# A change to a kernel

A Trainium2 kernel in raw Bass. Each change is traced through the code before it is run; then its result is given, and at the end why.

## The inputs

From the reference program:

~~~python
kernel_name = 'mk_decoder_postln_d1_seqx_r8_c2f9c2'
~~~

The reference program's inputs, by name, type and shape:

~~~text
x: float32 [4, 256, 128]
ctx_1024: float32 [4, 512, 128]
mask_1x1xSxS2_bk1: bool [1, 1, 256, 512]
L0_attn_Q: float32 [16, 64, 128]
L0_attn_K: float32 [16, 64, 128]
L0_attn_V: float32 [16, 64, 128]
L0_attn_O: float32 [128, 1024]
L0_xattn_Wq: float32 [128, 128]
L0_xattn_bq: float32 [128]
L0_xattn_Wk: float32 [128, 128]
L0_xattn_bk: float32 [128]
L0_xattn_Wv: float32 [128, 128]
L0_xattn_bv: float32 [128]
L0_xattn_Wo: float32 [128, 128]
L0_xattn_bo: float32 [128]
L0_ffn_norm_weight: float32 [128]
L0_ffn_gate_w: float32 [8, 128]
L0_ffn_w1: float32 [8, 256, 128]
L0_ffn_b1: float32 [8, 256]
L0_ffn_w2: float32 [8, 128, 256]
L0_ffn_b2: float32 [8, 128]
~~~

## The kernel

This version passes the check below. Parts that the changes do not touch are left out, as marked.

~~~python
from contextlib import ExitStack
import concourse.bass as bass
from concourse import mybir
F32 = mybir.dt.float32
BF16 = mybir.dt.bfloat16
U8 = mybir.dt.uint8
U32 = mybir.dt.uint32
I32 = mybir.dt.int32
ALU = mybir.AluOpType
ACT = mybir.ActivationFunctionType
AX = mybir.AxisListType
B, S, D = 4, 256, 128
SK = 512
H, DH = 16, 64
XH, XD = 16, 8
E, F = 8, 256
P = 128
QT = S // P
KT = SK // P
TILES = B * QT
TOK = B * S
NEG_CAUSAL = -1.0e10
NEG_MASK = -1.0e30
# ... lines 24 to 27 left out
PARTS = 3
# ... lines 29 to 31 left out
def wait_alone(eng, passed, sem, value):
    eng.wait_ge(sem, value)
    eng.sem_inc(passed, 1)
class Steps:
    def __init__(self, eng, sem, i=0, per=0, base=0):
        self.eng, self.sem, self.i, self.per, self.base, self.n = eng, sem, i, per, base, 0
# ... lines 38 to 47 left out
ROW_LEAD, ROWS_A_STEP, OUT_STEP = 2, 3, 3
# ... lines 49 to 56 left out
        self.rows = XH // self.heads * QT
        self.k0, self.width = tiles[0] * P, self.n * P
# ... lines 59 to 64 left out
def build(nc, x, ctx_in, mask, aQ, aK, aV, aO, Wq, bq, Wk, bk, Wv, bv, Wo, bo, norm_w, gate_w,
          w1, b1, w2, b2, c_ident, c_causal, c_rope, c_fill, c_iota, out):
    with ExitStack() as top:
        def sb(name, shape, dt=F32, scope=top):
            return scope.enter_context(nc.sbuf_tensor(name, shape, dt))
        def sem(name):
            return top.enter_context(nc.semaphore(name))
        x_n = sb("x_n", [P, TILES, D])
        x2_n = x_n
        ident = sb("ident", [P, P])
# ... lines 75 to 79 left out
        ps = [top.enter_context(nc.psum_tensor(f"ps{i}", [P, 512], F32)) for i in range(2)]
        ps2 = [top.enter_context(nc.psum_tensor(f"pd{i}", [P, 1024], F32)) for i in range(2)]
        psx = [top.enter_context(nc.psum_tensor(f"px{i}", [P, 512], F32)) for i in range(2)]
# ... lines 83 to 87 left out
        flag_ready = sem("flag_ready")
        row_scores = sem("row_scores"); row_max = sem("row_max")
        with ExitStack() as att:
            identb = sb("identb", [P, P], BF16, att)
            early_open = sb("early_open", [1, 1], I32, att)
# ... lines 93 to 98 left out
            maskb = sb("maskb", [P, QT, SK], BF16, att)
# ... lines 100 to 104 left out
            z_T = sb("z_T", [P, 8, S], scope=att)
# ... lines 106 to 119 left out
        last = nc.tensor.matmul(bank[:, q * D:(q + 1) * D], z_T[:, j, q * P:(q + 1) * P], o_T[:, j, :],
                                start=(j == 0), stop=(j == 7))
# ... lines 122 to 125 left out
        last = nc.vector.bn_aggr(mv[:, q, :], stats[:, q, :])
# ... lines 127 to 129 left out
        last = nc.vector.tensor_scalar(dst[:, q, :], res[:, q, :], mv[:, q, 0:1], rstd[:, q:q + 1],
                                       ALU.subtract, ALU.mult)
# ... lines 132 to 139 left out
def q_round(eng, g, b, value, stored, loaded):
# ... lines 141 to 144 left out
    rows = XD * PARTS
# ... lines 146 to 148 left out
def row_scores_unit(nc, pe, g, plan, b, i, done):
    ps, q_op, k_op, identb, maskb = (g[k] for k in ("ps", "q_op", "k_op", "identb", "maskb"))
    h0, q = i // QT * plan.heads, i % QT
    for hh in range(plan.heads):
        dst = ps[i % 2][:, hh * plan.width:(hh + 1) * plan.width]
        ks = slice(plan.k0, plan.k0 + plan.width)
        nc.tensor.matmul(dst, identb[:, :], maskb[:, q, ks], start=True, stop=False)
        last = nc.tensor.matmul(dst, q_op[0:SROWS, h0 + hh, b * S + q * P:b * S + (q + 1) * P],
                                k_op[0:SROWS, b, h0 + hh, ks], start=False, stop=True)
    last.then_inc(done, 1)
def row_max_unit(nc, g, plan, b, i, done):
    h0, q = i // QT * plan.heads, i % QT
    nc.vector.tensor_reduce(g["nmax"][:, b, q, h0:h0 + plan.heads],
                            g["ps"][i % 2][:, :].rearrange("p (h k) -> p h k", k=plan.width), AX.X, ALU.max,
                            negate=True).then_inc(done, 1)
def self_block(nc, g):
    passed = g["passed"]
    (x, ctx_in, mask, aQ, aK, aV, aO, Wq, bq, Wk, bk, Wv, bv, Wo, bo, norm_w, gate_w, b1, b2, c_ident, c_causal,
     c_rope, c_iota, c_fill) = (
        g[k] for k in ("x", "ctx_in", "mask", "aQ", "aK", "aV", "aO", "Wq", "bq", "Wk", "bk", "Wv", "bv", "Wo",
                       "bo", "norm_w", "gate_w", "b1", "b2", "c_ident", "c_causal", "c_rope", "c_iota", "c_fill"))
    (x_n, x1b, x1c, x1_T, ident, identb, xw_T, xws_T, cols, cols_s, bv_bc, bo_bc, b2_n, rope, maskb, mask_T, v_aug,
     neghalf, iota, ps, ps2, psx, k_parts_d, q_parts_d, k_op, q_op, z_T, o_T, rot, q_parts, big, ops_loaded, res,
     stats, mv, rstd) = (
        g[k] for k in ("x_n", "x1b", "x1c", "x1_T", "ident", "identb", "xw_T", "xws_T", "cols", "cols_s", "bv_bc",
                       "bo_bc", "b2_n", "rope", "maskb", "mask_T", "v_aug", "neghalf", "iota", "ps", "ps2", "psx",
                       "k_parts_d", "q_parts_d", "k_op", "q_op", "z_T", "o_T", "rot", "q_parts", "big",
                       "ops_loaded", "res", "stats", "mv", "rstd"))
    early_open, row_scores, row_max = g["early_open"], g["row_scores"], g["row_max"]
    with ExitStack() as st:
        def sb(name, shape, dt=F32):
            return st.enter_context(nc.sbuf_tensor(name, shape, dt))
        def sem(name):
            return g["top"].enter_context(nc.semaphore(name))
        qk_T = big[:, 0:H * D].rearrange("p (h d) -> p h d", h=H)
        v_n = big[:, H * D:2 * H * D].rearrange("p (t f) -> p t f", t=QT)
        y_T = sb("y_T", [P, 8, S])
        causal = sb("causal", [P, S])
        v_T = sb("v_T", [P, H * DH])
        x_T = sb("x_T", [P, TOK])
# ... lines 189 to 193 left out
        rinv = sb("rinv", [P, 4, 2])
        ctx_n = sb("ctx_n", [P, KT, D])
        ctx_T = sb("ctx_T", [P, SK])
        k_parts = sb("k_parts", [P, PARTS, SK], BF16)
        rows = sb("rows", [27, D])
# ... lines 199 to 210 stand in the diff
        open_max = sem("open_max"); open_ready = sem("open_ready"); open_summed = sem("open_summed")
        flag_ready = g["flag_ready"]
        consts_ready = sem("consts_ready"); setup_ready = sem("setup_ready")
        setup_dve = sem("setup_dve"); setup_act = sem("setup_act")
        xb_ready = sem("xb_ready"); proj_ready = sem("proj_ready"); proj_dve = sem("proj_dve")
        proj_act = sem("proj_act"); score_ready = sem("score_ready"); masked = sem("masked")
        exp_ready = sem("exp_ready"); rinv_ready = sem("rinv_ready"); prob_ready = sem("prob_ready")
        prob_T_ready = sem("prob_T_ready"); prob_T_copied = sem("prob_T_copied"); pv_ready = sem("pv_ready")
        z_copied = sem("z_copied"); var_ready = sem("var_ready"); rstd_ready = sem("rstd_ready")
        x1_ready = sem("x1_ready")
        kparts_ready = sem("kparts_ready"); kparts_stored = sem("kparts_stored")
        qparts_ready = sem("qparts_ready"); qparts_stored = sem("qparts_stored")
        dve_chain = sem("dve_chain"); dve_ln = sem("dve_ln"); dve_q = sem("dve_q"); pool_chain = sem("pool_chain")
        STEP_ITEMS = {0: ["ctx"], 1: ["y4", "y5"], 2: ["v0", "v2"], 4: ["k0", "k1"], 5: ["o0"], 6: ["o1"], 7: ["cv"],
                      9: ["y6", "y7"], 10: ["v1", "v3"], 11: ["xt"], 12: ["q"], 13: ["next-y0", "next-y1"],
# ... lines 226 to 240 stand in the diff
            def __init__(self, b, first, last):
                self.b, self.first, self.last = b, first, last
            def items(self, t):
                return (STEP_FIRST if self.first else STEP_LAST if self.last else STEP_ITEMS).get(t, ())
            def names(self):
                return FIRST_ALL if self.first else ITEMS_LAST if self.last else ITEMS
            def at(self, name):
                return FIRST_ALL.index(name, len(BEFORE)) if self.first else self.names().index(name)
            def bank(self, name):
                return ps[self.at(name) % 2]
            def made(self, name):
                return self.at(name) + 1 if self.first else self.b * NI + (NI_FIRST - NI) + self.at(name) + 1
            def base(self, eng):
                return 0 if self.first else self.b * COUNT[eng] + (COUNT_FIRST[eng] - COUNT[eng])
            def emptied_at(self, n):
                names = self.names()
                eng = by(names[n])
                return eng, self.base(eng) + sum(by(m) == eng for m in names[:n + 1])
            def emptied(self, name):
                return self.emptied_at(self.at(name))[1]
        def wait_bank(pe, pl, name):
            n = pl.at(name) - 2
            if n >= 0:
                eng, v = pl.emptied_at(n)
                pe.wait_ge(proj_act if eng == "act" else proj_dve, v)
            else:
                pe.wait_ge(proj_act, pl.base("act"))
                pe.wait_ge(proj_dve, pl.base("dve"))
# ... lines 269 to 271 left out
        def turn_bank(h):
            return (psT, psS[0], psS[1], psT)[(h + 3) % 4]
        def row_units(plan, t):
            n = ROW_LEAD * plan.rows
            each = -(-n // (H + 4 - ROW_STEP))
            return [(j // plan.rows, j % plan.rows) for j in range(each * (t - ROW_STEP), min(each * (t - ROW_STEP + 1), n))
                    ] if t >= ROW_STEP else []
        psS = [ps2[0][:, 0:512], ps2[0][:, 512:1024], ps2[1][:, 0:512], ps2[1][:, 512:1024]]
        psT = psx[0]
        psZ = psx[1]
        banks = [ps[0][:, :], ps[1][:, :]] + psS + [psx[0][:, :], psx[1][:, :]]
        block = st.enter_context(nc.Block())
        @block.sync
# ... lines 285 to 302 stand in the diff
            sp.dma_start(bo_bc[:, :], one(bo).broadcast_to((P, D))).then_inc(ld_bc, 16)
            sp.dma_start(iota[:, :], c_iota.broadcast_to((P, E))).then_inc(ld_bc, 16)
            sp.dma_start(k_op[SROWS:TROWS, :, :, :].rearrange("p b h k -> p (b h k)"),
                         c_fill[1:2, :].broadcast_to((PARTS, B * XH * SK))).then_inc(ops_loaded, 16)
            sp.sem_inc(kparts_stored, 1)
            sp.sem_inc(qparts_stored, 1)
            sp.wait_ge(flag_ready, 1)
            def body(pl, plan):
# ... lines 311 to 313 left out
                ks = slice(plan.k0, plan.k0 + plan.width)
                if not pl.last:
                    sp.wait_ge(proj_ready, pl.made("ctx"))
# ... lines 317 to 332 left out
                with sp.Fori(0, B - 2) as i:
                    body(Place(i + 1, False, False), plan)
                body(Place(B - 1, False, True), plan)
            for_either(sp, early_open, program)
# ... lines 337 to 342 stand in the diff
                for h in range(H):
                    s = h % 4
                    pool.wait_ge(rinv_ready, b * H + h + 1)
                    nc.gpsimd.tensor_tensor(prob[:, s, 0:P], prob[:, s, 0:P],
                                            rinv[:, s, 0:1].broadcast_to((P, P)), ALU.mult)
                    nc.gpsimd.tensor_tensor(prob[:, s, P:3 * P], prob[:, s, P:3 * P],
                                            rinv[:, s, 1:2].broadcast_to((P, S)), ALU.mult).then_inc(prob_ready, 1)
# ... lines 350 to 356 left out
            body(Place(0, True, False))
            with pool.Fori(0, B - 2) as i:
                body(Place(i + 1, False, False))
            body(Place(B - 1, False, True))
# ... lines 361 to 380 stand in the diff
                act.wait_ge(proj_ready, ready)
                nc.scalar.activation(v_n[:, n // 2, (n % 2) * 512:(n % 2) * 512 + 512], bank[:, :],
                                     ACT.Copy).then_inc(proj_act, 1)
            def exps(b, h):
                s = h % 4
                act.wait_ge(masked, b * H + h + 1 + 4)
# ... lines 387 to 390 left out
            def take_prob_T(b, h):
                act.wait_ge(prob_T_ready, b * H + h + 1 + 4)
                act.wait_ge(pv_ready, b * H + h + (5 if h % 4 else 1))
                nc.scalar.activation(prob_T[:, slot(h), :], turn_bank(h)[:, 0:3 * P], ACT.Copy).then_inc(prob_T_copied, 1)
            def take_z(b, h):
                j = h // 2 % 8
                act.wait_ge(pv_ready, b * H + h + 4 + 8)
                nc.scalar.activation(z_T[:, j:j + 2, :], psZ[:, :].rearrange("p (a c) -> p a c", a=2),
                                     ACT.Copy).then_inc(z_copied, 1)
            def step(pl, plan, t):
# ... lines 401 to 407 left out
                for name in pl.items(t):
                    if by(name) != "act":
                        continue
                    if name == "ctx":
                        act.wait_ge(proj_ready, pl.made(name))
                        nc.scalar.activation(ctx_T[:, 0:plan.width], pl.bank(name)[:, 0:plan.width],
                                             ACT.Copy).then_inc(proj_act, 1)
                    elif name == "s-rows":
# ... lines 416 to 421 stand in the diff
                                             ACT.Copy).then_inc(proj_act, 1)
                    elif name == "xt":
                        act.wait_ge(proj_ready, pl.made(name))
                        nc.scalar.activation(x1_T[:, :], pl.bank(name)[:, 0:S], ACT.Copy).then_inc(proj_act, 1)
                    else:
                        v_copy(int(name[-1]), pl.made(name), pl.bank(name))
# ... lines 428 to 431 left out
                    for t in range(H):
                        step(Place(i + 1, False, False), plan, t)
                for t in range(H + 5):
                    step(Place(B - 1, False, True), plan, t)
# ... lines 436 to 469 stand in the diff
            def turn_four(bank, src):
                for c in range(4):
                    last = nc.tensor.transpose(bank[:, c * P:(c + 1) * P], src(c), ident[:, :])
                last.then_inc(proj_ready, 1)
            def item(pl, plan, name):
# ... lines 475 to 491 stand in the diff
                    turn_four(bank, lambda c: xw_raw[:, c, :])
                elif name == "s-rows":
                    pe.wait_ge(rows_s_ready, 2)
                    nc.tensor.transpose(bank[:, 0:27], rows[:, :], ident[0:27, 0:27])
                    nc.tensor.transpose(bank[:, 32:34], rows_s[:, :], ident[0:2, 0:2]).then_inc(proj_ready, 1)
                elif name in ("s-o0", "s-o1"):
                    pe.wait_ge(ld_o, 16)
                    turn_four(bank, lambda c: o_raw[:, (4 * int(name[-1]) + c) * P:(4 * int(name[-1]) + c + 1) * P])
                elif name in ("s-mask0", "s-mask1"):
                    pe.wait_ge(identb_ready, 1)
                    mbank = bank.ap().bitcast(BF16)[:, 0:2 * S].rearrange("p (k q) -> p k q", k=2)
                    for k in range(2):
                        kt = 2 * int(name[-1]) + k
                        for q in range(QT):
                            last = nc.tensor.transpose(mbank[:, k, q * P:(q + 1) * P],
                                                       maskb[:, q, kt * P:(kt + 1) * P], identb[:, :])
                    last.then_inc(proj_ready, 1)
                elif name in ("k0", "k1"):
                    pe.wait_ge(proj_act, pl.emptied("ctx"))
                    if pl.first:
                        pe.wait_ge(proj_dve, pl.emptied("s-xw"))
                    w = xw_T[:, 1, :] if name == "k0" else xws_T[:, 1, :]
                    nc.tensor.matmul(bank[:, 0:plan.width], w, ctx_T[:, 0:plan.width], start=True, stop=True).then_inc(proj_ready, 1)
                elif name == "cv":
# ... lines 516 to 518 left out
                    last.then_inc(proj_ready, 1)
                elif name in ("o0", "o1"):
                    if name == "o0":
                        pe.wait_ge(z_copied, b * (H // 4))
                    out_proj(nc, bank, z_T, o_T, int(name[1])).then_inc(proj_ready, 1)
                elif name == "xt":
                    pe.wait_ge(x1_ready, b)
                    for q in range(QT):
                        last = nc.tensor.transpose(bank[:, q * P:(q + 1) * P], x1c[:, q, :], ident[:, :])
                    last.then_inc(proj_ready, 1)
                else:
                    pe.wait_ge(proj_act, pl.emptied("xt"))
                    for n, w in enumerate((xw_T[:, 0, :], xws_T[:, 0, :])):
                        last = nc.tensor.matmul(bank[:, n * S:(n + 1) * S], w, x1_T[:, :], start=True, stop=True)
                    last.then_inc(proj_ready, 1)
            def score_four(pl, h):
                b = pl.b
# ... lines 536 to 542 stand in the diff
                pe.wait_ge(prob_T_copied, b * H + h - 4 + 2 if h or not pl.first else 0)
                for g2 in range(2):
                    j = (h // 2 + g2) % 4
                    two = [(psS[2 * g2 + i], slice(DH * i, DH * (i + 1))) for i in range(2)]
                    for bank, r in two:
                        nc.tensor.matmul(bank[:, 0:P], y_T[r, 2 * j, 0:P], y_T[r, 2 * j + 1, 0:P], start=True, stop=True)
                    for bank, r in two:
                        nc.tensor.matmul(bank[:, P:3 * P], y_T[r, 2 * j, P:2 * P], y_T[r, 2 * j + 1, :], start=True,
                                         stop=True).then_inc(score_ready, 1)
            def turn(b, h):
                pe.wait_ge(prob_ready, b * H + h + 1)
                t = h + 3
                if t % 4 in (1, 2):
                    pe.wait_ge(masked, b * H + min(t - 1, H - 1) + 1 + 4)
                else:
                    pe.wait_ge(prob_T_copied, b * H + h + (0 if t % 4 == 0 else -2) + 2)
                for c in range(3):
                    last = nc.tensor.transpose(turn_bank(h)[:, c * P:(c + 1) * P],
                                               prob[:, h % 4, c * P:(c + 1) * P], ident[:, :])
                last.then_inc(prob_T_ready, 1)
            def pv_four(pl, h):
                b = pl.b
                if h == 0:
                    pe.wait_ge(proj_act, pl.emptied("v2"))
                if h == 8:
                    pe.wait_ge(proj_act, pl.emptied("v3"))
                v = lambda n, t: v_n[:, t, (n % H) * DH:(n % H + 1) * DH]
                pe.wait_ge(z_copied, b * (H // 4) + h // 4)
                for h2 in (h, h + 2):
                    pe.wait_ge(prob_T_copied, b * H + h2 + 2 + 2)
                    z = psZ[:, (h2 - h) * P:(h2 - h) * P + S]
                    two = [(h2 + i, slice(DH * i, DH * (i + 1))) for i in range(2)]
                    for n, r in two:
                        nc.tensor.matmul(z[r, 0:P], v(n, 0), prob_T[:, slot(n), 0:P], start=True, stop=True)
                    for n, r in two:
                        nc.tensor.matmul(z[r, P:S], v(n, 0), prob_T[:, slot(n), P:S], start=True, stop=False)
                    for n, r in two:
                        last = nc.tensor.matmul(z[r, P:S], v(n, 1), prob_T[:, slot(n), S:3 * P], start=False, stop=True)
                    last.then_inc(pv_ready, 2)
            def step(pl, plan, t):
# ... lines 583 to 588 left out
                if pl.last:
                    for rb, i in row_units(plan, t):
                        if rb == 0 and i == 0:
                            pe.wait_ge(proj_dve, pl.emptied("q"))
                            pe.wait_ge(ops_loaded, 16 * (OPS_FIXED + (B - 1) * OPS_K + (B - 2) * OPS_Q))
                        pe.wait_ge(row_max, rb * plan.rows + i + 1)
# ... lines 595 to 606 stand in the diff
                with pe.Fori(0, B - 2) as i:
                    for t in range(H):
                        step(Place(i + 1, False, False), plan, t)
                for t in range(H + 4):
                    step(Place(B - 1, False, True), plan, t)
# ... lines 612 to 643 stand in the diff
                dve.wait_ge(proj_ready, ready)
                nc.vector.tensor_copy(y_T[:, 2 * (j % 4):2 * (j % 4) + 2, :],
                                      bank[:, :].rearrange("p (a c) -> p a c", a=2)).then_inc(proj_dve, 1)
            def mask_scores(b, h):
                s = h % 4
                dve.wait_ge(prob_T_ready, b * H + h + 1)
                wait_alone(dve, passed, score_ready, b * H + h + 1)
                nc.vector.tensor_tensor_reduce(prob[:, s, 0:P], psS[h % 4][:, 0:P], causal[:, P:2 * P], -1.0,
                                               3.0e38, ALU.add, ALU.min, nmax[:, s, 0:1])
                nc.vector.tensor_tensor_reduce(prob[:, s, P:3 * P], psS[h % 4][:, P:3 * P], causal[:, :], -1.0,
                                               3.0e38, ALU.add, ALU.min, nmax[:, s, 1:2]).then_inc(masked, 1)
# ... lines 655 to 657 left out
            four = lambda v: v.rearrange("p (a c) -> p a c", a=4)
            def item(pl, plan, name, ch, chl, chq):
                b, bank, width = pl.b, pl.bank(name), plan.width
                if name[0] == "y":
                    take_y(int(name[1]), pl.made(name), bank)
                    return
                if name.startswith("next-"):
                    take_y(int(name[-1]), pl.made(name), bank)
                    return
                dve.wait_ge(proj_ready, pl.made(name))
                if name == "s-xw":
                    nc.vector.tensor_copy(xw_T[:, :, :], four(bank[:, :]))
                    pairs = lambda v: v.rearrange("p a (i two) -> p a i two", two=2)
                    for i in range(2):
# ... lines 672 to 677 stand in the diff
                    kt = 2 * int(name[-1])
                    nc.vector.tensor_copy(mask_T[:, kt:kt + 2, :], bank.ap().bitcast(BF16)[:, 0:2 * S].rearrange(
                        "p (k q) -> p k q", k=2)).then_inc(proj_dve, 1)
                elif name in ("k0", "k1"):
                    if pl.first and name == "k0":
                        dve.wait_ge(proj_act, pl.emptied("s-rows"))
# ... lines 684 to 688 left out
                    nc.vector.scalar_tensor_tensor(rot[:, n, 0:width], bank[:, 0:width], bias,
                                                   rope[:, n, plan.k0:plan.k0 + width], ALU.add,
                                                   ALU.mult).then_inc(proj_dve, 1)
                    if n == 1:
                        dve.wait_ge(proj_dve, pl.emptied("k1"))
# ... lines 694 to 701 left out
                elif name == "cv":
                    heads = lambda v, t: v.rearrange("p (t h d) -> p t h d", t=t, h=XH)
                    nc.vector.tensor_tensor(v_aug[:, b, plan.t0:, :, 0:XD].rearrange("p t h d -> p t h d"),
                                            heads(bank[:, 0:width], plan.n),
                                            heads(bv_bc[:, :], 1).broadcast_to((P, plan.n, XH, XD)),
                                            ALU.add).then_inc(proj_dve, 1)
                elif name in ("o0", "o1"):
                    q = int(name[1])
                    nc.vector.tensor_tensor(res[:, q, :], bank[:, q * D:(q + 1) * D],
                                            x_n[:, bass.ds(2 * b - 2 + q, 1), :].rearrange("p a d -> p (a d)"),
                                            ALU.add).then_inc(proj_dve, 1)
                    if q == 1:
                        dve.wait_ge(proj_dve, pl.emptied("o1"))
                        moments(nc, chl, res, stats, mv, var_ready, passed)
                elif name == "q":
                    for n, bias in enumerate((cols, cols_s)):
                        last = nc.vector.scalar_tensor_tensor(rot[:, n, 0:S], bank[:, n * S:(n + 1) * S], bias[:, 0:1],
                                                              rope[:, n, 0:S], ALU.add, ALU.mult)
                    last.then_inc(proj_dve, 1)
            def body(pl, plan):
# ... lines 722 to 725 left out
                for t in range(H + 4 if pl.last else H):
# ... lines 727 to 732 left out
                    if pl.last:
                        for rb, i in row_units(plan, t):
                            dve.wait_ge(row_scores, rb * plan.rows + i + 1)
                            row_max_unit(nc, g, plan, rb, i, row_max)
# ... lines 737 to 740 left out
                        nc.vector.tensor_tensor(x1b[:, bass.ds(2 * b - 2, 2), :], x1c[:, :, :], both(bo_bc[:, :]),
                                                ALU.add)
                    if t == (13 if pl.last else 15) and not pl.first:
                        dve.wait_ge(proj_dve, pl.emptied("q"))
# ... lines 745 to 751 stand in the diff
                        if by(name) == "dve":
                            item(pl, plan, name, ch, chl, chq)
                ch.done()
                if not pl.first:
# ... lines 756 to 765 stand in the diff
                    body(Place(i + 1, False, False), plan)
                body(Place(B - 1, False, True), plan)
            for_either(dve, early_open, program)
def mixture(nc, g, st, sem, c):
    passed = g["passed"]
    (x2_n, ident, cols, b2_n, neghalf, iota, ps, ps2, psx, out) = (
        g[k] for k in ("x2_n", "ident", "cols", "b2_n", "neghalf", "iota", "ps", "ps2", "psx", "out"))
# ... lines 773 to 777 left out
    HALF = TOK // 2
    def sb(name, shape, dt=F32):
        return st.enter_context(nc.sbuf_tensor(name, shape, dt))
# ... lines 781 to 792 left out
    comb_T = old[3][0:E, 0:TOK]
    gate_T = old[3][0:E, TOK:2 * TOK]
# ... lines 795 to 829 left out
    def scalar(act):
        for e in range(2):
            act.wait_ge(w_copied, 1)
            nc.scalar.activation(w1_cur[:, e, :, :], w1_T[:, 2 * e:2 * e + 2, :], ACT.Copy).then_inc(w1c_ready, 1)
        act.sem_inc(gelu_done, 4)
        def take_gates(hf):
            act.wait_ge(gates_T, hf + 1)
            nc.scalar.activation(gate_T[:, hf * HALF:(hf + 1) * HALF], ps2[0][0:E, hf * HALF:(hf + 1) * HALF],
                                 ACT.Copy).then_inc(gates_copied, 1)
# ... lines 839 to 852 left out
        for hf in range(2):
            act.wait_ge(comb_turned, hf + 1)
            nc.scalar.activation(comb_T[:, hf * HALF:(hf + 1) * HALF], ps2[hf][0:E, 512:1024],
                                 ACT.Copy).then_inc(comb_copied, 1)
# ... lines 857 to 859 left out
    def tensor(pe, turn_tokens):
        pe.sem_inc(hid_ready, 8)
        pe.sem_inc(o_ready, 4)
# ... lines 863 to 935 left out
    def vector(dve, mean_squares, scale_tokens, take_tokens):
# ... lines 937 to 952 left out
        for hf in range(2):
            nc.vector.tensor_scalar(acc[:, 4 * hf:4 * hf + 4, :], x2_n[:, 4 * hf:4 * hf + 4, :], 2.0, None,
                                    ALU.mult).then_inc(o_added, 1)
# ... lines 956 to 1019 left out
def cross_and_moe_block(nc, g):
# ... lines 1021 to 1023 left out
     early_open, nmax, row_scores, row_max) = (
# ... lines 1025 to 1028 left out
    with ExitStack() as st:
        def sb(name, shape, dt=F32):
            return st.enter_context(nc.sbuf_tensor(name, shape, dt))
        def sem(name):
            return g["top"].enter_context(nc.semaphore(name))
# ... lines 1034 to 1041 left out
        z_T = sb("z_Tx", [P, S])
# ... lines 1043 to 1088 left out
        def _(sp):
            sp.sem_inc(shift_loaded, 1)
# ... lines 1091 to 1107 left out
        def _(pool):
            pool.sem_inc(x2_done, 1)
            def program(plan):
                def shift_parts(b):
                    ch = Steps(pool, pool_chain, b, 4)
                    pool.wait_ge(shift_turned, b + 1)
                    pool.wait_ge(row_max, (b + 1) * plan.rows + 2)
# ... lines 1115 to 1121 left out
                def layer_norm(b):
# ... lines 1123 to 1130 left out
                    nc.gpsimd.tensor_tensor(x2c[:, :, :], mid[:, :, :], wide(rstd[:, :]), ALU.mult).then_inc(x2_done, 1)
# ... lines 1132 to 1150 left out
        def _(act):
            act.sem_inc(probs, 2)
            act.sem_inc(z_copied, 1)
            def take_w(n):
                act.wait_ge(w_turned, n + 1)
                dst = (w1_T, w2_T)[n % 2]
                nc.scalar.activation(dst[:, 4 * (n // 2):4 * (n // 2) + 4, :], psW[n % 4].rearrange("p (a c) -> p a c", a=4),
                                     ACT.Copy).then_inc(w_copied, 1)
            def copy_shift(b, bank, c0=0):
# ... lines 1160 to 1162 left out
                nc.scalar.activation(m_T[:, :], bank.ap()[0:PARTS * XH, c0:c0 + S // 2].bitcast(BF16),
                                     ACT.Copy).then_inc(shift_copied, 1)
            def program(plan):
# ... lines 1166 to 1170 left out
                def copy_z(b, gr):
                    act.wait_ge(pv_done, b * units + (gr + 1) * n + 4)
                    act.wait_ge(z_turned, b * 4 + gr + 1)
                    nc.scalar.activation(z_aug[:, gr % 2, :], psx[0][:, 0:S],
                                         ACT.Copy).then_inc(z_copied, 1)
                def body(b, first, rows, last):
                    for u in range(OUT_STEP + 1 if last else units):
# ... lines 1178 to 1182 left out
                        if u == 1 and not last:
                            act.wait_ge(pv_done, b * units + 4)
                            nc.scalar.activation(v_cur[:, plan.tiles[0]:, :, :].rearrange("p t h d -> p (t h d)"),
                                                 v_aug[:, b, plan.tiles[0]:, :, :].rearrange("p t h d -> p (t h d)"),
                                                 ACT.Copy).then_inc(v_ready, 1)
                        if u == 0 and first:
                            act.wait_ge(x1t_ready, 1)
                            nc.scalar.activation(x1_T[:, :], psz, ACT.Copy).then_inc(x1t_copied, 1)
# ... lines 1191 to 1201 left out
        def _(pe):
            pe.sem_inc(z_turned, 2)
            pe.sem_inc(shift_turned, 1)
            pe.sem_inc(pv_done, 4)
# ... lines 1206 to 1215 left out
            def turn_w(n, scores_through):
# ... lines 1217 to 1221 left out
                src = (w1_raw, w2_raw.rearrange("p e (t f) -> p (e t) f", t=2))[n % 2]
# ... lines 1223 to 1237 left out
            def program(plan):
                n, units, width, k0 = plan.n, plan.units, plan.width, plan.k0
                def row_unit(b, i):
                    pe.wait_ge(row_max, b * plan.rows + i + 1)
                    row_scores_unit(nc, pe, g, plan, b, i, row_scores)
                def col_unit(b, u):
                    gr, kt = u // n, plan.tiles[u % n]
                    pe.wait_ge(probs, b * units + u + 1)
                    for hh in range(4):
                        dst = ps2[u % 2][:, hh * S:(hh + 1) * S]
# ... lines 1248 to 1268 left out
                def body(b, first, rows, last_body):
                    for u in range(OUT_STEP + 1 if last_body else units):
# ... lines 1271 to 1293 left out
                        if u == OUT_STEP and not first:
                            pe.wait_ge(z_normed, b * 4 + 1)
                            pe.wait_ge(out_taken, b + 1)
                            if rows:
                                made = min(ROWS_A_STEP * (u + 1), plan.rows)
                                pe.wait_ge(row_max, (b + ROW_LEAD) * plan.rows + made + 2)
# ... lines 1300 to 1333 left out
        def _(dve):
            dve.wait_ge(o_made, 2)
            nc.vector.tensor_tensor(res[:, :, :], psx[0][:, 0:S].rearrange("p (q d) -> p q d", q=QT),
                                    x_n[:, 2 * B - 2:2 * B, :], ALU.add).then_inc(o_out, 1)
# ... lines 1338 to 1340 left out
            dve.sem_inc(out_taken, 2)
            dve.sem_inc(z_normed, 1)
            dve.sem_inc(t_ready, 1)
            dve.sem_inc(t_copied, 1)
            dve.sem_inc(x2c_copied, 1)
# ... lines 1346 to 1357 left out
            def take_tokens(bb, bank):
                dve.wait_ge(t_turned, bb + 1)
                nc.vector.tensor_scalar(t_T[:, bass.ds(bb * S, S)], bank[:, 0:S], cols[:, NORM_COL:NORM_COL + 1], None,
                                        ALU.mult).then_inc(t_copied, 1)
# ... lines 1362 to 1379 left out
            def program(plan):
                n, units, width = plan.n, plan.units, plan.width
                def row_unit(b, i):
                    dve.wait_ge(row_scores, b * plan.rows + i + 1)
                    row_max_unit(nc, g, plan, b, i, row_max)
                def norm_z(b, gr):
# ... lines 1386 to 1392 left out
                    nc.vector.tensor_tensor(z_n[:, :, h0:h0 + 4, :], z[:, :, :, 0:XD],
                                            rsum[:, :, :].rearrange("p q (h a) -> p q h a", a=1).broadcast_to((P, QT, 4, XD)),
                                            ALU.mult).then_inc(z_normed, 1)
                def body(b, first, rows, last_body):
                    for u in range(OUT_STEP + 1 if last_body else units):
# ... lines 1398 to 1406 left out
                        if u == OUT_STEP and not first:
                            dve.wait_ge(zn_turned, b)
                            nc.vector.tensor_copy(z_T[:, :], psm).then_inc(zn_copied, 1)
# ... lines 1410 to 1433 left out
def _constants():
    import numpy as np
    causal = np.zeros((P, S), np.float32)
# ... lines 1437 to 1447 left out
def kernel(**inputs):
# ... lines 1449 to 1453 left out
    def give(name, a):
        a = np.ascontiguousarray(a)
        arrays[name] = a
        args.append(nc.dram_tensor(name, a.shape, mybir.dt.from_np(a.dtype), kind="ExternalInput").ap())
# ... lines 1458 to 1463 left out
    args.append(nc.dram_tensor("out_0", (B, S, D), F32, kind="ExternalOutput").ap())
# ... lines 1465 to 1467 left out
~~~

## The check

Each version is built for the chip and then run in the instruction-level simulator with its race detector on. The run must end, and the outputs must be finite and agree with the reference within bounds. A version can fail by a data race, a semaphore race, a deadlock, NaN or inf, wrong values, a read of memory that it has not written, or a refusal by the build. The simulator fills memory that was never written with NaN and refuses most reads of bytes that still belong to an earlier tile. The race detector takes semaphore waits and drains, with what follows from them, as order. Queue order serves between TensorE's matmuls and transposes, except in the row-tile case below; on another engine it does not order a compute instruction's write after an earlier compute instruction's read, whatever the distance. It also counts as data races, when nothing orders them, two engines on one PSUM bank and 32-partition quadrant, reads included; two matmuls from different row tiles of one tiling mode into one bank and quadrant; and two Pool instructions in which different Q7 cores both read or both write the same 16 partitions, the cores being counted from each operand's start partition. A wait on an engine's compute instruction covers its earlier compute instructions. Most reads of SBUF or PSUM bytes last written under another tensor's name are refused, padding included.

## Change 1, to the kernel above

~~~diff
--- before.py
+++ after.py
@@ -199,12 +199,12 @@
         rows_s = sb("rows_s", [2, D])
         mask_raw = sb("mask_raw", [P, QT, SK], U8)
         open_row = sb("open_row", [P, 2])
-        q_raw = y_T[:, 0:4, :].rearrange("p a b -> p (a b)").rearrange("p (j d) -> p j d", j=8)
+        q_raw = z_T[:, 4:8, :].rearrange("p a b -> p (a b)").rearrange("p (j d) -> p j d", j=8)
         k_raw = z_T[:, 0:4, :].rearrange("p a b -> p (a b)").rearrange("p (j d) -> p j d", j=8)
         v_raw = v_n[:, 0, :].rearrange("p (j d) -> p j d", j=8)
         o_raw = x1b[:, :, :].rearrange("p t d -> p (t d)")
         xw_raw = prob_T[:, 0:4, 0:D]
-        ld_x = sem("ld_x"); ld_qk = [sem(f"ld_qk{n}") for n in range(2)]; ld_v = sem("ld_v"); ld_o = sem("ld_o")
+        ld_x = sem("ld_x"); ld_xr = sem("ld_xr"); ld_q = [sem(f"ld_q{n}") for n in range(2)]; ld_k = [sem(f"ld_k{n}") for n in range(2)]; ld_v = sem("ld_v"); ld_o = sem("ld_o")
         ld_id = sem("ld_id"); ld_ca = sem("ld_ca"); ld_xw = sem("ld_xw"); ld_rows = sem("ld_rows")
         ld_mask = sem("ld_mask"); ld_tab = sem("ld_tab"); ld_bc = sem("ld_bc"); ld_ctx = sem("ld_ctx")
         identb_ready = sem("identb_ready"); maskb_ready = sem("maskb_ready"); rows_s_ready = sem("rows_s_ready")
@@ -226,15 +226,16 @@
                       14: ["next-y2", "next-y3"]}
         STEP_LAST = {**STEP_ITEMS, 13: [], 14: []}
         OF_LAST = ["o0", "o1", "xt", "q"]
-        BEFORE = ["next-y0", "next-y1", "next-y2", "next-y3"]
-        STEP_FIRST = {t: [n for n in STEP_ITEMS.get(t, []) if n not in OF_LAST] for t in range(H)}
-        for t, name in ((0, "s-rows"), (2, "s-xw"), (5, "s-o0"), (6, "s-o1"), (11, "s-mask0"), (12, "s-mask1")):
-            STEP_FIRST[t].append(name)
+        BEFORE = ["next-y0", "next-y1"]
+        STEP_FIRST = {0: ["y2", "y3"], 1: ["s-q1", "s-k1", "s-v0", "s-v1"], 2: ["v0", "v2", "s-xw"],
+                      3: ["y4", "y5", "ctx", "s-rows"], 4: ["k0", "k1"], 5: ["s-o0"], 6: ["s-o1", "s-x0"], 7: ["cv"],
+                      8: ["s-x1"], 9: ["y6", "y7"], 10: ["v1", "v3"], 11: ["s-mask0"], 12: ["s-mask1"],
+                      13: STEP_ITEMS[13], 14: STEP_ITEMS[14]}
         in_order = lambda steps: [n for t in range(H) for n in steps.get(t, ())]
         ITEMS, ITEMS_LAST, FIRST_ALL = in_order(STEP_ITEMS), in_order(STEP_LAST), BEFORE + in_order(STEP_FIRST)
         NI, NI_FIRST = len(ITEMS), len(FIRST_ALL)
         assert NI_FIRST % 2 == 0 and NI % 2 == 0
-        by = lambda n: "act" if n.replace("next-", "")[0] == "v" or n in ("ctx", "xt", "s-rows", "s-o0") else "dve"
+        by = lambda n: "act" if n.replace("next-", "")[0] == "v" or n in ("ctx", "xt", "s-rows", "s-o0", "s-k1", "s-v0", "s-x0") else "dve"
         COUNT = {e: sum(by(n) == e for n in ITEMS) for e in ("act", "dve")}
         COUNT_FIRST = {e: sum(by(n) == e for n in FIRST_ALL) for e in ("act", "dve")}
         class Place:
@@ -285,18 +286,17 @@
         def _(sp):
             half = lambda w, n: w[n * H // 2:(n + 1) * H // 2].rearrange("(j two) h m -> (two h) j m", two=2)
             xv = x.rearrange("b (t p) m -> p (b t) m", p=P)
+            sp.dma_start(x_n[:, 0:QT, :], xv[:, 0:QT, :]).then_inc(ld_x, 16)
             for n in range(2):
-                sp.dma_start(q_raw[:, 4 * n:4 * n + 4, :], half(aQ, n)).then_inc(ld_qk[n], 16)
-            sp.dma_start(x_n[:, 0:4, :], xv[:, 0:4, :]).then_inc(ld_x, 16)
-            sp.dma_start(x_n[:, 4:8, :], xv[:, 4:8, :]).then_inc(ld_x, 16)
-            sp.dma_start(mask_raw[:, :, :], mask.rearrange("a b (t p) k -> p (a b t) k", p=P)).then_inc(ld_mask, 16)
+                sp.dma_start(q_raw[:, 4 * n:4 * n + 4, :], half(aQ, n)).then_inc(ld_q[n], 16)
+            sp.dma_start(causal[:, :], c_causal).then_inc(ld_ca, 16)
             sp.dma_start(v_raw, aV.rearrange("(j two) h m -> (two h) j m", two=2)).then_inc(ld_v, 16)
-            sp.dma_start(causal[:, :], c_causal).then_inc(ld_ca, 16)
             for n, w in enumerate((Wq, Wk, Wv, Wo)):
                 sp.dma_start(xw_raw[:, n, :], w).then_inc(ld_xw, 16)
             sp.dma_start(ctx_n[:, :, :], ctx_in[0].rearrange("(t p) m -> p t m", p=P)).then_inc(ld_ctx, 16)
             sp.dma_start(rope[:, :, :], c_rope).then_inc(ld_tab, 16)
             sp.dma_start(o_raw, aO).then_inc(ld_o, 16)
+            sp.dma_start(x_n[:, QT:, :], xv[:, QT:, :]).then_inc(ld_xr, 16)
             one = lambda v: v.rearrange("(a n) -> a n", a=1)
             sp.dma_start(b2_n[:, :], b2).then_inc(ld_bc, 16)
             sp.dma_start(bv_bc[:, :], one(bv).broadcast_to((P, D))).then_inc(ld_bc, 16)
@@ -337,6 +337,8 @@
         @block.gpsimd
         def _(pool):
             pool.memset(neghalf[:, :], -0.5).then_inc(consts_ready, 1)
+            pool.wait_ge(ld_mask, 16)
+            nc.gpsimd.tensor_scalar(maskb[:, :, :], mask_raw[:, :, :], NEG_MASK, None, ALU.mult).then_inc(maskb_ready, 1)
             pool.memset(v_aug[:, :, :, :, XD:XD + 1], 1.0).then_inc(consts_ready, 1)
             def body(pl):
                 b = pl.b
@@ -361,20 +363,17 @@
         @block.scalar
         def _(act):
             half = lambda w, n: w[n * H // 2:(n + 1) * H // 2].rearrange("(j two) h m -> (two h) j m", two=2)
-            for n in range(2):
-                act.dma_start(k_raw[:, 4 * n:4 * n + 4, :], half(aK, n)).then_inc(ld_qk[n], 16)
             act.dma_start(ident[:, :], c_ident).then_inc(ld_id, 16)
+            act.dma_start(k_raw[:, 0:4, :], half(aK, 0)).then_inc(ld_k[0], 16)
+            act.dma_start(mask_raw[:, :, :], mask.rearrange("a b (t p) k -> p (a b t) k", p=P)).then_inc(ld_mask, 16)
+            act.dma_start(k_raw[:, 4:8, :], half(aK, 1)).then_inc(ld_k[1], 16)
             one = lambda v: v.rearrange("(a n) -> a n", a=1)
             for r0, n, v in ((0, 1, one(bq)), (1, 1, one(bk)), (2, 1, one(norm_w)), (3, E, gate_w),
                              (11, 2 * E, b1.rearrange("e (t p) -> (e t) p", p=P))):
                 act.dma_start(rows[r0:r0 + n, :], v).then_inc(ld_rows, 16)
-            def take(n, dst, src):
-                act.wait_ge(setup_ready, n + 1)
-                nc.scalar.activation(dst, src, ACT.Copy).then_inc(setup_act, 1)
-            take(1, qk_T[:, 4:8, :], banks[1].rearrange("p (a c) -> p a c", a=4))
-            take(3, qk_T[:, 12:16, :], banks[3].rearrange("p (a c) -> p a c", a=4))
-            take(5, x_T[:, 512:1024], banks[5])
-            take(7, v_T[:, 512:1024], banks[7])
+            act.wait_ge(setup_ready, 3)
+            nc.scalar.activation(qk_T[:, 8:12, :], psS[1].rearrange("p (a c) -> p a c", a=4),
+                                 ACT.Copy).then_inc(setup_act, 1)
             act.wait_ge(flag_ready, 1)
             act.sem_inc(prob_T_copied, 2)
             def v_copy(n, ready, bank):
@@ -416,6 +415,14 @@
                         act.wait_ge(proj_ready, pl.made(name))
                         nc.scalar.activation(cols[:, :], pl.bank(name)[:, 0:27], ACT.Copy)
                         nc.scalar.activation(cols_s[:, :], pl.bank(name)[:, 32:34], ACT.Copy).then_inc(proj_act, 1)
+                    elif name == "s-k1":
+                        act.wait_ge(proj_ready, pl.made(name))
+                        nc.scalar.activation(qk_T[:, 12:16, :], pl.bank(name)[:, :].rearrange("p (a c) -> p a c", a=4),
+                                             ACT.Copy).then_inc(proj_act, 1)
+                    elif name in ("s-v0", "s-x0"):
+                        act.wait_ge(proj_ready, pl.made(name))
+                        nc.scalar.activation(v_T[:, 0:512] if name == "s-v0" else x_T[:, S:S + 512], pl.bank(name)[:, :],
+                                             ACT.Copy).then_inc(proj_act, 1)
                     elif name == "s-o0":
                         act.wait_ge(proj_ready, pl.made(name))
                         nc.scalar.activation(o_T[:, 0:4, :], pl.bank(name)[:, :].rearrange("p (a c) -> p a c", a=4),
@@ -436,34 +443,32 @@
             for_either(act, early_open, program)
         @block.tensor
         def _(pe):
-            def transposes(n, src):
-                for c in range(4):
-                    last = nc.tensor.transpose(banks[n][:, c * P:(c + 1) * P], src(c), ident[:, :])
+            def transposes(bank, count, src):
+                for c in range(count):
+                    last = nc.tensor.transpose(bank[:, c * P:(c + 1) * P], src(c), ident[:, :])
                 last.then_inc(setup_ready, 1)
-            pe.wait_ge(ld_id, 16)
-            for n in range(4):
-                pe.wait_ge(ld_qk[n % 2], 32)
-                transposes(n, lambda c: (q_raw, k_raw)[n // 2][:, 4 * (n % 2) + c, :])
-            pe.wait_ge(ld_x, 32)
-            for n in range(4, 6):
-                transposes(n, lambda c: x_n[:, 4 * (n - 4) + c, :])
-            pe.wait_ge(ld_v, 16)
-            for n in range(6, 8):
-                transposes(n, lambda c: v_raw[:, 4 * (n - 6) + c, :])
-            pe.wait_ge(open_ready, 1)
-            pe.wait_ge(setup_dve, 2)
-            nc.tensor.matmul(banks[2][0:1, 0:1], open_row[:, 1:2], open_row[:, 1:2], start=True,
-                             stop=True).then_inc(open_summed, 1)
-            pe.wait_ge(setup_act, 4)
-            pe.wait_ge(setup_dve, 4)
-            pe.wait_ge(flag_ready, 1)
-            pe.sem_inc(pv_ready, 8)
-            pe.sem_inc(prob_T_ready, 4)
             def y_proj(b, j, bank):
                 for i in range(2):
                     last = nc.tensor.matmul(bank[:, i * S:(i + 1) * S], qk_T[:, 8 * i + j, :], x_T[:, bass.ds(b * S, S)],
                                             start=True, stop=True)
                 last.then_inc(proj_ready, 1)
+            pe.wait_ge(ld_id, 16)
+            pe.wait_ge(ld_x, 16)
+            transposes(psS[2], QT, lambda c: x_n[:, c, :])
+            pe.wait_ge(ld_q[0], 16)
+            transposes(psS[0], 4, lambda c: q_raw[:, c, :])
+            pe.wait_ge(ld_k[0], 16)
+            transposes(psS[1], 4, lambda c: k_raw[:, c, :])
+            pe.wait_ge(setup_dve, 2)
+            pe.wait_ge(setup_act, 1)
+            y_proj(0, 0, ps[0])
+            pe.wait_ge(open_ready, 1)
+            nc.tensor.matmul(psT[0:1, 0:1], open_row[:, 1:2], open_row[:, 1:2], start=True,
+                             stop=True).then_inc(open_summed, 1)
+            y_proj(0, 1, ps[1])
+            pe.wait_ge(flag_ready, 1)
+            pe.sem_inc(pv_ready, 8)
+            pe.sem_inc(prob_T_ready, 4)
             def v_proj(n, bank):
                 nc.tensor.matmul(bank[:, :], xb_T[:, (n // 2) * P:(n // 2 + 1) * P],
                                  v_T[:, (n % 2) * 512:(n % 2) * 512 + 512], start=True, stop=True).then_inc(proj_ready, 1)
@@ -475,17 +480,40 @@
                 b, bank = pl.b, pl.bank(name)
                 wait_bank(pe, pl, name)
                 if name[0] == "y":
+                    if pl.first and name == "y4":
+                        pe.wait_ge(proj_dve, pl.emptied("s-q1"))
+                        pe.wait_ge(proj_act, pl.emptied("s-k1"))
                     y_proj(b, int(name[1]), bank)
                 elif name[0] == "v":
                     if name == "v0":
                         pe.wait_ge(xb_ready, b + 1)
+                        if pl.first:
+                            pe.wait_ge(proj_act, pl.emptied("s-v0"))
+                    if name == "v1" and pl.first:
+                        pe.wait_ge(proj_dve, pl.emptied("s-v1"))
                     v_proj(int(name[1]), bank)
                 elif name.startswith("next-y"):
+                    if pl.first:
+                        pe.wait_ge(proj_act, pl.emptied("s-x0"))
+                        pe.wait_ge(proj_dve, pl.emptied("s-x1"))
                     y_proj(b + 1, int(name[-1]), bank)
                 elif name == "ctx":
                     pe.wait_ge(ld_ctx, (b + 1) * 16)
                     for c, kt in enumerate(plan.tiles):
                         last = nc.tensor.transpose(bank[:, c * P:(c + 1) * P], ctx_n[:, kt, :], ident[:, :])
+                    last.then_inc(proj_ready, 1)
+                elif name in ("s-q1", "s-k1"):
+                    pe.wait_ge((ld_q if name == "s-q1" else ld_k)[1], 16)
+                    turn_four(bank, lambda c: (q_raw if name == "s-q1" else k_raw)[:, 4 + c, :])
+                elif name in ("s-v0", "s-v1"):
+                    pe.wait_ge(ld_v, 16)
+                    turn_four(bank, lambda c: v_raw[:, 4 * int(name[-1]) + c, :])
+                elif name == "s-x0":
+                    pe.wait_ge(ld_xr, 16)
+                    turn_four(bank, lambda c: x_n[:, QT + c, :])
+                elif name == "s-x1":
+                    for c in range(2):
+                        last = nc.tensor.transpose(bank[:, c * P:(c + 1) * P], x_n[:, QT + 4 + c, :], ident[:, :])
                     last.then_inc(proj_ready, 1)
                 elif name == "s-xw":
                     pe.wait_ge(ld_xw, 64)
@@ -536,7 +564,7 @@
                 if h >= 8:
                     pe.wait_ge(proj_dve, pl.emptied(f"y{h // 2 + 1}"))
                 elif pl.first:
-                    pe.wait_ge(proj_dve, h // 2 + 2)
+                    pe.wait_ge(proj_dve, pl.emptied("y3") if h else 2)
                 else:
                     pe.wait_ge(proj_dve, pl.base("dve"))
                 pe.wait_ge(masked, b * H + h + 4)
@@ -595,12 +623,6 @@
                         row_scores_unit(nc, pe, g, plan, rb, i, row_scores)
                 if t % 4 == 3 and (t >= 7 or not pl.first):
                     pv_four(pl, t - 7)
-            y_proj(0, 0, ps[0])
-            y_proj(0, 1, ps[1])
-            pe.wait_ge(proj_dve, 1)
-            y_proj(0, 2, ps[0])
-            pe.wait_ge(proj_dve, 2)
-            y_proj(0, 3, ps[1])
             def program(plan):
                 for t in range(H):
                     step(Place(0, True, False), plan, t)
@@ -612,32 +634,16 @@
             for_either(pe, early_open, program)
         @block.vector
         def _(dve):
-            def take(n, dst, src):
-                dve.wait_ge(setup_ready, n + 1)
-                nc.vector.tensor_copy(dst, src).then_inc(setup_dve, 1)
             dve.wait_ge(ld_id, 16)
             nc.vector.tensor_copy(identb[:, :], ident[:, :]).then_inc(identb_ready, 1)
-            take(0, qk_T[:, 0:4, :], banks[0].rearrange("p (a c) -> p a c", a=4))
-            take(2, qk_T[:, 8:12, :], banks[2].rearrange("p (a c) -> p a c", a=4))
-            dve.wait_ge(ld_mask, 16)
-            nc.vector.tensor_scalar(maskb[:, :, :], mask_raw[:, :, :], NEG_MASK, None, ALU.mult).then_inc(maskb_ready, 1)
+            dve.wait_ge(setup_ready, 1)
+            nc.vector.tensor_copy(x_T[:, 0:S], psS[2][:, 0:S]).then_inc(setup_dve, 1)
+            dve.wait_ge(setup_ready, 2)
+            nc.vector.tensor_copy(qk_T[:, 0:4, :], psS[0].rearrange("p (a c) -> p a c", a=4)).then_inc(setup_dve, 1)
             dve.wait_ge(maskb_ready, 1)
             nc.vector.tensor_reduce(open_row[:, 0:1], maskb[:, :, 0:(KT - 1) * P], AX.XY, ALU.max).then_inc(open_max, 1)
             dve.wait_ge(open_max, 1)
             nc.vector.tensor_scalar(open_row[:, 1:2], open_row[:, 0:1], -1.0, None, ALU.is_ge).then_inc(open_ready, 1)
-            take(4, x_T[:, 0:512], banks[4])
-            take(6, v_T[:, 0:512], banks[6])
-            dve.wait_ge(open_summed, 1)
-            nc.vector.tensor_copy(early_open[:, :], banks[2][0:1, 0:1]).then_inc(flag_ready, 1)
-            dve.wait_ge(ld_rows, 80)
-            pair = lambda v: v.rearrange("p (i two) -> p i two", two=2)
-            for i in range(2):
-                nc.vector.tensor_copy(pair(rows_s[:, :])[:, :, i], pair(rows[0:2, :])[:, :, 1 - i]).then_inc(rows_s_ready, 1)
-            dve.wait_ge(ld_ca, 16)
-            dve.wait_ge(setup_act, 4)
-            dve.wait_ge(flag_ready, 1)
-            dve.sem_inc(masked, 4)
-            dve.sem_inc(row_max, 2)
             def copy_xb(b):
                 nc.vector.tensor_copy(xb_T[:, :], x_T[:, bass.ds(b * S, S)]).then_inc(xb_ready, 1)
             def take_y(j, ready, bank):
@@ -672,6 +678,12 @@
                         last = nc.vector.tensor_copy(pairs(xws_T[:, :, :])[:, :, :, i],
                                                      pairs(four(bank[:, :])[:, 0:2, :])[:, :, :, 1 - i])
                     last.then_inc(proj_dve, 1)
+                elif name == "s-q1":
+                    nc.vector.tensor_copy(qk_T[:, 4:8, :], four(bank[:, :])).then_inc(proj_dve, 1)
+                elif name == "s-v1":
+                    nc.vector.tensor_copy(v_T[:, 512:1024], bank[:, :]).then_inc(proj_dve, 1)
+                elif name == "s-x1":
+                    nc.vector.tensor_copy(x_T[:, S + 512:TOK], bank[:, 0:S]).then_inc(proj_dve, 1)
                 elif name == "s-o1":
                     nc.vector.tensor_copy(o_T[:, 4:8, :], four(bank[:, :])).then_inc(proj_dve, 1)
                 elif name in ("s-mask0", "s-mask1"):
@@ -745,7 +757,15 @@
                         chq.link(nc.vector.tensor_tensor(rot[:, 0, 0:S], rot[:, 0, 0:S], rot[:, 1, 0:S], ALU.add))
                         dve.wait_ge(qparts_stored, (b - 1) * 16 + 1)
                         split_queries(nc, chq, rot, q_parts, qparts_ready)
+                    if t == 1 and pl.first:
+                        dve.wait_ge(ld_rows, 80)
+                        pair = lambda v: v.rearrange("p (i two) -> p i two", two=2)
+                        for i in range(2):
+                            nc.vector.tensor_copy(pair(rows_s[:, :])[:, :, i],
+                                                  pair(rows[0:2, :])[:, :, 1 - i]).then_inc(rows_s_ready, 1)
                     if t == 15 and not pl.last:
+                        if pl.first:
+                            dve.wait_ge(proj_act, pl.emptied("s-x0"))
                         dve.wait_ge(proj_ready, pl.made("v3"))
                         copy_xb(b + 1)
                     for name in pl.items(t):
@@ -756,10 +776,14 @@
                     chl.done()
                     chq.done()
             take_y(0, 1, ps[0])
+            dve.wait_ge(open_summed, 1)
+            nc.vector.tensor_copy(early_open[:, :], psT[0:1, 0:1]).then_inc(flag_ready, 1)
             take_y(1, 2, ps[1])
             copy_xb(0)
-            take_y(2, 3, ps[0])
-            take_y(3, 4, ps[1])
+            dve.wait_ge(ld_ca, 16)
+            dve.wait_ge(flag_ready, 1)
+            dve.sem_inc(masked, 4)
+            dve.sem_inc(row_max, 2)
             def program(plan):
                 body(Place(0, True, False), plan)
                 with dve.Fori(0, B - 2) as i:
~~~

### Trace

1. Hunks in order.
- Names: `q_raw` moves from `y_T` to `z_T[:, 4:8, :]`. `ld_qk` becomes `ld_q[2]` and `ld_k[2]`, and `ld_xr` is new.
- Item lists: `BEFORE` shrinks to two names. `STEP_FIRST` is rewritten with s-q1, s-k1, s-v0, s-v1, s-x0, s-x1 and y2..y5. `by` gains three act names.
- SP: x_n loads split as 0:2 and 2:8; mask leaves the queue.
- Pool: now computes `maskb`.
- ACT: k and mask loads, one setup copy from psS[1], and new items s-k1, s-v0, s-x0.
- PE: opening on psS[2], psS[0], psS[1], psT, ps[0], ps[1]; new items; the `score_four` wait changes; the old y0..y3 lines go.
- DVE: opening reduced, three new items, rows_s moved to t == 1, an extra wait before `copy_xb(1)`, and the pre-increments moved.

2. Index table. FIRST_ALL: 0 next-y0, 1 next-y1, 2 y2, 3 y3, 4 s-q1, 5 s-k1, 6 s-v0, 7 s-v1, 8 v0, 9 v2, 10 s-xw, 11 y4, 12 y5, 13 ctx, 14 s-rows, 15 k0, 16 k1, 17 s-o0, 18 s-o1, 19 s-x0, 20 cv, 21 s-x1, 22 y6, 23 y7, 24 v1, 25 v3, 26 and 27 s-mask, 28..31 next-y0..3. NI_FIRST is 32, even. The two opening `y_proj` calls raise proj_ready to 2, so `made("y2")` = 3 matches. The two opening `take_y` calls give proj_dve 2, counted as names 0 and 1. `index(name, 2)` finds next-y0 at 28.

3. Engine counts. Act order is s-k1, s-v0, v0, v2, ctx, s-rows, s-o0, s-x0, v1, v3. Each branch ends in one `then_inc(proj_act, 1)`. "s-v1", "s-q1" and "s-x1" begin with "s" and are not in the tuple, so they go to dve, where each has a branch with one increment. For place b = 1 `base` equals COUNT_FIRST; the bank parity holds.

4. Opening on PE. Could a wait be circular? ld_x gives transposes into psS[2] (setup_ready 1), q into psS[0] (2), k into psS[1] (3). DVE copies at 1 and 2, ACT at 3. PE then waits `setup_dve, 2` and `setup_act, 1`, and projects y0 into ps[0]. It waits `open_ready`, which needs `maskb_ready` from Pool, which needs only `ld_mask`. Its DMA is issued by ACT before ACT waits on anything. The flag matmul writes psT; DVE runs `take_y(0, 1, ps[0])`, waits open_summed, copies the flag; PE waits flag_ready. No engine waits ahead of itself.

5. Banks reused after the opening. score_four(0) writes psS[0..3]; readers of psS[2] and psS[0] are covered by setup_dve 2, the reader of psS[1] by setup_act 1. psT is rewritten by `turn`, after `pe.wait_ge(flag_ready, 1)`. No two engines meet in one bank.

6. Data of the opening y. `y_proj(0, 0)` reads qk_T 0 and 8 and x_T[0:256]; all are waited for. y1, y2, y3 read qk_T up to 3 and 11, the same first halves. y4 waits `emptied("s-q1")` and `emptied("s-k1")`, so qk_T 4:8 and 12:16 are filled. y5..y7 follow in PE order.

7. `copy_xb(0)` reads x_T[0:256], written by DVE itself. Is a wait between them? The Trainium skill's VectorE page says the DRAIN alone does not make a same-engine read-after-write safe. `dve.wait_ge(open_max, 1)` waits on a DVE instruction later than the x_T copy, which covers it.

8. y_T. y2 and y3 write slots 4..7; q_raw no longer lies there. score_four(0) uses j = 0, 1 and waits for proj_dve 2; score_four(4) uses j = 2, 3 and waits `emptied("y3")`, which is 4. For h = 8 the wait is y5, for h = 12 it is y7. y4 overwrites slots 0..1 at step 3. The line that starts each `score_four` is left out, but `turn` requires mask t-1 of the next four at t = h + 3, placing the fours at steps 0, 4, 8 and 12. `take_y` waits proj_ready 12, a PE increment later than score_four(0), so its reads are finished.

9. Raw staging in z_T. q_raw takes the upper 1024 floats and k_raw the lower 1024, without overlap. The first overwrite is `take_z(0, 0)`, waiting pv_ready 12, reached by `pv_four` at t = 7. s-q1 and s-k1 were issued on PE at t = 1, so that wait covers them.

10. v_raw in v_n[:, 0, :]. The first overwrite is the v0 copy by ACT after proj_ready 9, and s-v1 incremented to 8 before it. v0 waits `emptied("s-v0")`, v1 waits `emptied("s-v1")`, and v2 and v3 use the same halves of v_T. xw_raw in prob_T is still turned at step 2, before any `turn`.

11. x_T remainder. s-x0 turns x_n 2..5 into x_T[256:768]; s-x1 turns x_n 6 and 7 into [768:1024]. PE waits both before next-y. `copy_xb(1)` reads 256:512, waiting `emptied("s-x0")`. `copy_xb(3)` reads DVE's own s-x1 bytes after `dve.wait_ge(proj_dve, pl.emptied("q"))` in body b = 2. `res` reads x_n 0:2 at b = 1, ordered through setup_ready; later x_n tiles are ordered through PE's ld_xr wait and proj_ready.

12. Dense steps: can PE stall on an item of the same step? Step 1: s-v0 waits s-q1 (DVE) and s-v1 waits s-k1 (ACT). Neither needs a later PE instruction, as score_four(0) has given all four heads. Step 2: s-xw waits v0 on ACT. Step 3: ctx waits y4 and s-rows waits y5, both DVE. If PE places items before turn(0), would DVE need turn(0)? `mask_scores(0, 3)` needs prob_T_ready 4, the pre-increment. The order of exps and `take_prob_T` in the ACT step, and of DVE's rinv, stands in left-out lines; the printed waits close no cycle.

13. rows_s. DVE fills it at t = 1 after `ld_rows, 80`; PE uses it at step 3 after rows_s_ready 2. k0 on DVE waits `emptied("s-rows")`, set by ACT at step 3. PE k0 waits ctx and s-xw. SP waits `made("ctx")` = 14, the ctx increment itself.

14. maskb on Pool. `tensor_scalar` reads U8 SBUF and writes BF16 SBUF, with no PSUM. PE reads it for s-mask after `identb_ready` only; the order comes from open_ready, since DVE waited `maskb_ready` first and PE waited `open_ready`. The Trainium skill does not list an exclusion of this form for GpSimd; each core works on its own partitions. neghalf's increment stays first.

15. Removed waits. The waits for `setup_act, 4` on PE and DVE covered ACT's copies into qk_T, x_T and v_T halves, now guarded by items. `ld_ca` stays ahead of `sem_inc(masked, 4)` and the first mask. Semaphores grow by three and SBUF not at all.

16. Weighing. No printed line leaves a new access unordered. The riskiest are the staging of q in z_T, closed by `act.wait_ge(pv_ready, b * H + h + 4 + 8)`, and the four-item step 3, whose remaining doubt is in left-out order. A Pool build refusal is the next, smaller doubt. The forecast is a pass.

Verdict before the run: it passes the check (chance of passing: 77 in 100).

### Result

The version passed the check. It also gave the right result on a Trainium2 chip.

## Why change 1 passed

A near version failed with a semaphore race:

~~~text
SemaphoreRace: SP (I-64) increments semaphore 107:ld_x from 16 to 32 and is not ordered after PE (I-1523)'s wait for it >= 16, which can be met by SP (I-52) (incremented it to 16) and also by this update: on hardware the wait may pass after either.
~~~

From that version to this one:

~~~diff
--- before.py
+++ after.py
@@ -205,5 +205,5 @@
         o_raw = x1b[:, :, :].rearrange("p t d -> p (t d)")
         xw_raw = prob_T[:, 0:4, 0:D]
-        ld_x = sem("ld_x"); ld_q = [sem(f"ld_q{n}") for n in range(2)]; ld_k = [sem(f"ld_k{n}") for n in range(2)]; ld_v = sem("ld_v"); ld_o = sem("ld_o")
+        ld_x = sem("ld_x"); ld_xr = sem("ld_xr"); ld_q = [sem(f"ld_q{n}") for n in range(2)]; ld_k = [sem(f"ld_k{n}") for n in range(2)]; ld_v = sem("ld_v"); ld_o = sem("ld_o")
         ld_id = sem("ld_id"); ld_ca = sem("ld_ca"); ld_xw = sem("ld_xw"); ld_rows = sem("ld_rows")
         ld_mask = sem("ld_mask"); ld_tab = sem("ld_tab"); ld_bc = sem("ld_bc"); ld_ctx = sem("ld_ctx")
@@ -297,5 +297,5 @@
             sp.dma_start(rope[:, :, :], c_rope).then_inc(ld_tab, 16)
             sp.dma_start(o_raw, aO).then_inc(ld_o, 16)
-            sp.dma_start(x_n[:, QT:, :], xv[:, QT:, :]).then_inc(ld_x, 16)
+            sp.dma_start(x_n[:, QT:, :], xv[:, QT:, :]).then_inc(ld_xr, 16)
             one = lambda v: v.rearrange("(a n) -> a n", a=1)
             sp.dma_start(b2_n[:, :], b2).then_inc(ld_bc, 16)
@@ -510,5 +510,5 @@
                     turn_four(bank, lambda c: v_raw[:, 4 * int(name[-1]) + c, :])
                 elif name == "s-x0":
-                    pe.wait_ge(ld_x, 32)
+                    pe.wait_ge(ld_xr, 16)
                     turn_four(bank, lambda c: x_n[:, QT + c, :])
                 elif name == "s-x1":
~~~

The easiest place to break was the split load of `x_n`. SP issues `x_n[:, 0:QT, :]` first and `x_n[:, QT:, :]` much later, with no wait on PE between them. PE runs `pe.wait_ge(ld_x, 16)` right after its wait for `ld_id` and then transposes the first two tiles.

In the near version both DMAs incremented `ld_x`. The message says SP (I-64) takes `ld_x` from 16 to 32 and is not ordered after PE (I-1523)'s wait for 16, which SP (I-52) can also meet. Only two DMAs increment `ld_x` there, so SP (I-64) is the late load, SP (I-52) the early load and PE (I-1523) the opening wait. The rule comes from the message: a wait must not be one that a later increment could also meet when that increment is ordered neither after the wait nor after the increments that the wait counts. The Trainium skill's DMA page gives the hardware ground: two in-flight DMAs sharing a semaphore can mix their engines' increments, so a count of 16 does not prove that the first has landed.

Here `.then_inc(ld_xr, 16)` gives the late load its own semaphore, and `pe.wait_ge(ld_xr, 16)` in `s-x0` replaces the wait for `ld_x` at 32. Each count of 16 now has one producer. `s-x1` follows on PE. The old kernel protected its shared `ld_x` by waiting only for the full 32. The same split is kept by `ld_q[n]` and `ld_k[n]`.

The trace in hindsight. The forecast was right. Recounting finds a slip in step 8: `q_raw` used to lie in `y_T[:, 0:4, :]`, the slots that y0 and y1 write, so slots 4..7 of y2 and y3 never held it. The move out of `y_T` is harmless all the same. The table in step 2, the counts 12, 14 and 32 and the three net semaphores all hold.

Steps 4 and 11 carry the load order, but only as data order. Step 11 cites "PE's ld_xr wait" without asking why `ld_x` could not serve both loads, so the risk shown by the near version went untested.

Step 8's "placing the fours at steps 0, 4, 8 and 12" is a guess about left-out lines: `turn(2)` at t = 5 needs head 4 masked, which only bounds the second four. Step 12 also rests on left-out order. The result settles its deadlock doubt and step 14's doubt about building the Pool `tensor_scalar`. Step 16 ranked the staging in `z_T` and the four-item step 3 as riskiest and did not weigh the semaphore.

To carry over. When one DMA load is split into an early and a late part with separate waits, check that the early wait's semaphore is not also incremented by the late part unless that DMA is ordered after the wait or after the early part's increments.
